# A change to a kernel

A Trainium2 kernel in raw Bass. Each change is traced through the code before it is run; then its result is given, and at the end why.

## The inputs

From the reference program:

~~~python
kernel_name = 'mk_adaln_attn_ffn_d1_seqx_r8_7fd052'
~~~

The reference program's inputs, by name, type and shape:

~~~text
x: float32 [8, 128, 256]
itok_B_0_6: int32 [8]
itok_Bx257_0_4111: int32 [8, 257]
itok_B_37_3939: int32 [8]
L0_cond_W: float32 [256, 256]
L0_cond_A: float32 [8, 16, 256]
L0_cond_Bm: float32 [8, 256, 16]
L0_cond_scalings: float32 [8]
L0_attn_W_in: float32 [8224, 256]
L0_attn_W_out: float32 [256, 2048]
L0_attn_gamma: float32 [2048]
L0_attn_beta: float32 [2048]
L0_attn_D: float32 [32, 64]
L0_cond2_Wq: float32 [256, 256]
L0_cond2_Wk: float32 [128, 256]
L0_cond2_Wv: float32 [128, 256]
L0_cond2_Wo: float32 [256, 256]
L0_cond2_q_norm_scale: float32 [32]
L0_cond2_k_norm_scale: float32 [32]
L0_cond2_k_blocks: float32 [4112, 4, 16, 32]
L0_cond2_v_blocks: float32 [4112, 4, 16, 32]
L0_ffn_w1: float32 [1024, 256]
L0_ffn_w2: float32 [256, 1024]
~~~

## The kernel

This version passes the check below. Parts that the changes do not touch are left out, as marked.

~~~python
from contextlib import ExitStack
import concourse.bass as bass
from concourse import mybir
F32 = mybir.dt.float32
F32R = mybir.dt.float32r
BF16 = mybir.dt.bfloat16
I32 = mybir.dt.int32
ALU = mybir.AluOpType
ACT = mybir.ActivationFunctionType
AX = mybir.AxisListType
P = 128
B, T, DM = 8, 128, 256
TOK = B * T
HALF = TOK // 2
KD = DM // P
H, HP = 32, 64
DI = H * HP
NG = 8
GH = H // NG
GW = GH * HP
FT = DI // P
WC = DM + 4
NP = B // 2
PT = 2 * T
RANK_ALL = 128
AH, AG, HD = 8, 4, 32
QK = (AH + AG) * HD
QL = 4
QW = AH * HD
KV = 2 * AG * HD
NBLK, BLK = 257, 16
CACHE_ROWS = 16 * NBLK * BLK
WIN = 128
NKEY = 2 * WIN
FF = 1024
FFT = FF // P
LN_EPS, RMS_EPS, Q_EPS = 1e-5, 1e-6, 1e-5
MAGIC = 12582912.0
NEG = -1.0e30
SM_SCALE = 1.0 / 16.0
TWO_PI = 6.283185307179586
TURN = (6.28125, 0.0019350051879882812, 3.019916050561733e-07)
PI_SAFE = 3.1415925
SKIP = 4096.0
SLOTS, LEAD = 17, 8
WROTE = SLOTS - LEAD
TROW = NBLK + LEAD
C_ID, C_EYE, C_JM, C_INV, C_P, C_AD, C_TAB, C_SLOT = 0, 128, 1152, 1408, 1424, 1425, 1426, 1434
C_ORD, C_N = 1434 + SLOTS, 1434 + SLOTS + B
class Count:
    def __init__(self):
        self.base, self.turn, self.per, self.k = 0, None, 0, 0
    def next(self):
        self.k += 1
        return self.now()
    def now(self):
        return self.base + self.k if self.turn is None else self.turn * self.per + (self.base + self.k)
    def enter(self, turn, per):
        self.base, self.turn, self.per, self.k = self.base + self.k, turn, per, 0
    def leave(self, turns):
        assert self.k == self.per, (self.k, self.per)
        self.base, self.turn, self.k = self.base + self.per * turns, None, 0
def build(nc, d, out):
    ctx = ExitStack()
    with ctx:
        def sb(name, shape, dt=F32, where=ctx):
            return where.enter_context(nc.sbuf_tensor(name, shape, dt))
        def sem(name):
            return ctx.enter_context(nc.semaphore(name))
        def sems(names):
            return [sem("s_" + name) for name in names.split()]
        dec_d = nc.dram_tensor("dec_scratch", [H, B, T], F32).ap()
        new_d = nc.dram_tensor("newkv_scratch", [TOK, KV], F32).ap()
# ... lines 74 to 145 left out
        s_wout, s_x1, s_x1t, s_x1e = sems("wout x1 x1t x1e")
        s_qkv, s_sq, s_v, s_msq, s_rms, s_qn, s_rot, s_qk, s_qr = sems("qkv sq v msq rms qn rot qk qr")
        s_q, s_qsq, s_qmsq, s_qrms, s_qqn, s_qrot = sems("q qsq qmsq qrms qqn qrot")
        s_qt, s_qte, s_qlo = sems("qt qte qlo")
        s_kt, s_kte, s_klo, s_sc, s_max, s_nb, s_exp = sems("kt kte klo sc max nb exp")
# ... lines 151 to 154 left out
        bank = ctx.enter_context(nc.psum_tensor("bank", [P, 8, 512], F32))
# ... lines 156 to 158 left out
        def sb1(name, shape, dt=F32):
            return sb(name, shape, dt, phase1)
# ... lines 161 to 198 left out
        kq_hi = sb("kq_hi", [P, 2, 512], F32R)
        kq_lo = sb("kq_lo", [P, 2, 512], F32R)
# ... lines 201 to 204 left out
        x1T = sb("x1T", [P, B, KD, P])
# ... lines 206 to 225 left out
        mx = sb("mx", [P, 2, AH])
        nb = sb("nb", [P, 2, AH])
# ... lines 228 to 257 left out
        def qkv_bank(n):
            return bank[:, 3 if n == B - 1 else 7, :]
        def first_head(n):
            return 0 if n < QL else AH
        def products_before(n):
            return 4 * min(n, QL) + 2 * max(n - QL, 0)
        block = ctx.enter_context(nc.Block())
        def mixer_over(eng):
            eng.wait_ge(s_y, NG * NP + 2)
            eng.wait_ge(s_gate, NG * NP + 2)
            eng.wait_ge(s_sz, NG * NP + 1)
            eng.wait_ge(s_x, NG * NP + 1)
            eng.wait_ge(s_wxz, NG)
# ... lines 271 to 323 left out
        def _(pool):
# ... lines 325 to 334 left out
            def slots_read():
                pool.wait_ge(s_taddr, 1)
                for b in range(B):
                    nc.gpsimd.indirect_dma_start(wtab[:, b, :], None, d["tables"],
                                                 bass.IndirectOffsetOnAxis(ap=taddr[:, b:b + 1], axis=0),
                                                 bounds_check=B * TROW - 1, oob_is_err=False).then_inc(s_wtab, 16)
            def cache_rows():
# ... lines 342 to 348 left out
                nc.gpsimd.tensor_tensor(chosen, key[:].unsqueeze(3).broadcast_to([P, 2, B, SLOTS]),
                                        slot_no.unsqueeze(1).unsqueeze(1).broadcast_to([P, 2, B, SLOTS]),
                                        ALU.subtract).then_inc(s_slot, 1)
                pool.wait_ge(s_slot, step.next())
                nc.gpsimd.tensor_scalar(chosen, chosen, 0.0, None, ALU.is_equal).then_inc(s_slot, 1)
# ... lines 354 to 371 left out
            def written_spans():
# ... lines 373 to 383 left out
                pool.wait_ge(s_slot, step.next())
                nc.gpsimd.tensor_tensor(key_or[:], key_or[:], key_lo[:], ALU.subtract).then_inc(s_slot, 1)
                pool.wait_ge(s_slot, step.next())
                nc.gpsimd.tensor_tensor(key_or[:], key_or[:], kv15[:].unsqueeze(2).broadcast_to([P, B, WROTE]),
                                        ALU.subtract).then_inc(s_slot, 1)
                pool.wait_ge(s_slot, step.next())
                nc.gpsimd.tensor_tensor(key_or[:], key_or[:], first_order.unsqueeze(2).broadcast_to([P, B, WROTE]),
# ... lines 391 to 396 left out
            def mixed(pairs):
                pool.wait_ge(s_y, pairs + 2)
            def winners(hf):
                def spans(x):
                    return x[:].rearrange("p b n -> p (b n)").unsqueeze(1).broadcast_to([P, B, B * WROTE])
# ... lines 402 to 404 left out
                mixed(4 + 4 * hf)
                nc.gpsimd.tensor_tensor(inside, at, spans(key_lo), ALU.subtract).then_inc(s_slot, 1)
                pool.wait_ge(s_slot, step.next())
                nc.gpsimd.tensor_scalar(inside, inside, 0.0, None, ALU.is_ge).then_inc(s_slot, 1)
                step.next()
                mixed(5 + 4 * hf)
                nc.gpsimd.tensor_tensor(below, at, spans(key_hi), ALU.subtract).then_inc(s_slot, 1)
                pool.wait_ge(s_slot, step.next())
                nc.gpsimd.tensor_scalar(below, below, 0.0, None, ALU.is_lt).then_inc(s_slot, 1)
# ... lines 414 to 437 left out
            def shifted(half):
                pool.wait_ge(s_wb, 1)
                pool.wait_ge(s_xin[half], 16)
                of = x1[:, half * NP:(half + 1) * NP, :]
                nc.gpsimd.tensor_tensor(of, of, rows[:, 1, :].unsqueeze(1).broadcast_to([P, NP, DM]), ALU.add).then_inc(s_xb, 1)
            def cached(b):
                nc.gpsimd.indirect_dma_start(kv_old[:, b, :], None, d["cache"],
                                             bass.IndirectOffsetOnAxis(ap=keyi[:, 0, b:b + 1], axis=0),
                                             bounds_check=CACHE_ROWS - 1, oob_is_err=False).then_inc(s_old, 16)
            shifted(0)
            for n in range(B):
# ... lines 449 to 460 left out
                for t, dst in enumerate((tsin, tcos)):
                    for a, (lo, heads) in enumerate(((0, AH), (QW, AG))):
                        if a or n < QL:
                            nc.gpsimd.tensor_tensor(
# ... lines 465 to 467 left out
                                ALU.mult).then_inc(s_rot, 1)
            def query_products(m):
                pool.wait_ge(s_qqn, m - QL + 1)
                pool.wait_ge(s_qr, 2 * m - 2)
                for t, dst in enumerate((tsin, tcos)):
                    nc.gpsimd.tensor_tensor(
                        dst[:, m % 2, 0:QW].rearrange("p (h e) -> p h e", e=HD),
                        qn[:, m % 2, 0:QW].rearrange("p (h e) -> p h e", e=HD),
                        rot[:, t, m, 0, :, :].rearrange("p u i -> p (u i)").unsqueeze(1).broadcast_to([P, AH, HD]),
                        ALU.mult).then_inc(s_qrot, 1)
            def written(b):
                for hf, dst in enumerate((kv_old, kv_new)):
                    nc.gpsimd.indirect_dma_start(dst[:, b, :], None, new_d,
                                                 bass.IndirectOffsetOnAxis(ap=wini[:, hf, b:b + 1], axis=0),
                                                 bounds_check=TOK - 1, oob_is_err=False).then_inc(s_kv[b], 16)
            pool.wait_ge(s_win, 1)
            query_products(QL)
            query_products(QL + 1)
            pool.wait_ge(s_newd[0], 16 * B // 2)
            pool.wait_ge(s_newd[1], 16 * B // 2)
            pool.wait_ge(s_old, 16 * B)
            for n in range(B):
                written(n)
                if n in (1, 2):
                    query_products(QL + 1 + n)
        @block.scalar
        def _(act):
            for u in range(4):
                m, half = u % 2, u // 2
                act.wait_ge(s_h0, u + 1)
                nc.scalar.copy(h0hi[:, m, half * HALF:(half + 1) * HALF], bank[:, 2 + u, :]).then_inc(s_h0hi, 1)
            for half in range(2):
                act.wait_ge(s_alog, half + 1)
# ... lines 501 to 506 left out
            def evict(g, n, u):
                m, half = u % 4, u // 4
                act.wait_ge(s_proj, g * 16 + (n * 16 + u + 17))
                nc.scalar.copy(bcT[:, m, half * HALF:(half + 1) * HALF], bank[:, u % 2, :]).then_inc(s_bc, 1)
            def high_bc(g):
                act.wait_ge(s_wbc_in, g * 16 + 32)
                act.wait_ge(s_proj, g * 16 + 24)
                nc.scalar.copy(wbc_hi[:], wbc[:]).then_inc(s_wbh, 1)
            def high_xz(g):
                act.wait_ge(s_wxz_in, g * 16 + 32)
                act.wait_ge(s_proj, g * 16 + 32)
                nc.scalar.copy(wxz_hi[:], wxz[:]).then_inc(s_wxh, 1)
            def skip(g, p):
                if p == 0:
                    act.wait_ge(s_dnow, g + 1)
                act.wait_ge(s_dx, g * NP + p + 1)
                act.wait_ge(s_y_free, g * NP + p + 1)
                for i in range(2):
                    of = nc.scalar.activation(xd[:, p % 2, i * PT:(i + 1) * PT], bank[:, 7, i * PT:(i + 1) * PT], ACT.Identity,
                                              scale=dnow[:, i:i + 1])
                of.then_inc(s_xd, 1)
            def squared(g, p):
                act.wait_ge(s_gate, g * NP + p + 3)
                act.wait_ge(s_sqs, g * NP + p + 3)
                nc.scalar.activation(ysq[:, p % 2, :].rearrange("p (i n) -> p i n", i=2),
                                     y_T[:, bass.ds(g * 2, 2), p * PT:(p + 1) * PT], ACT.Square).then_inc(s_ysq, 1)
            def group(g, more):
                for p in range(NP):
# ... lines 535 to 540 left out
                    act.wait_ge(s_proj, g * 16 + 2 * p + 26)
                    nc.scalar.copy(x_sb[:, p % 2, :], bank[:, 0, :]).then_inc(s_x, 1)
                    if p:
                        skip(g, p - 1)
# ... lines 545 to 569 left out
            mixer_over(act)
            nc.scalar.copy(rows[:].rearrange("p a n -> p (a n)"), bank[:, 1, :]).then_inc(s_wb, 1)
            def deviation(n):
                act.wait_ge(s_var, n + 1)
                nc.scalar.activation(std[:, n:n + 1], nvar[:, n:n + 1], ACT.Sqrt, scale=-1.0).then_inc(s_std, 1)
            def squares(n):
                s = n % 2
                act.wait_ge(s_qkv, n + 1)
                if n >= 2:
                    act.wait_ge(s_msq, n - 1)
                    act.wait_ge(s_newd[s], 16 * (n // 2))
                h0 = first_head(n)
                nc.scalar.activation(sq[:, s, h0 * HD:QK], qkv_bank(n)[:, h0 * HD:QK], ACT.Square).then_inc(s_sq, 1)
                nc.scalar.copy(kvrow[:, s, P:2 * P], qkv_bank(n)[:, QK:512]).then_inc(s_v, 1)
                act.wait_ge(s_msq, n + 1)
                nc.scalar.activation(rms[:, s, h0:AH + AG], msq[:, s, h0:AH + AG], ACT.Sqrt).then_inc(s_rms, 1)
            def query_squares(m):
                s = m % 2
                act.wait_ge(s_q, m - QL + 1)
                if m >= QL + 2:
                    act.wait_ge(s_qmsq, m - QL - 1)
                nc.scalar.activation(sq[:, s, 0:QW], bank[:, m, 0:QW], ACT.Square).then_inc(s_qsq, 1)
                act.wait_ge(s_qmsq, m - QL + 1)
                nc.scalar.activation(rms[:, s, 0:AH], msq[:, s, 0:AH], ACT.Sqrt).then_inc(s_qrms, 1)
            def weights_squared(a):
                w, w_in = ((w1, s_w1in), (w2, s_w2in))[a]
                act.wait_ge(w_in, 16)
                if a:
                    act.wait_ge(s_wss, 1)
                nc.scalar.activation(wr[:, a, :], w, ACT.Square, accum_out=wss[:, a:a + 1]).then_inc(s_wss, 1)
            act.wait_ge(s_ang, 1)
            nc.scalar.activation(trig[:].rearrange("p a b i -> p (a b i)"), rc.rearrange("p a b i -> p (a b i)"),
                                 ACT.Sin).then_inc(s_sin, 1)
            for n in range(B):
                deviation(n)
                if n:
                    squares(n - 1)
                if n == B - 1:
                    for m in range(2):
                        act.wait_ge(s_qt, m + 1)
                        nc.scalar.copy(kq_hi[:, m, 2 * P:4 * P], bank[:, 1 + m, 0:2 * P]).then_inc(s_qte, 1)
                act.wait_ge(s_x1t, n + 1)
                nc.scalar.copy(x1T[:, n, :, :].rearrange("p k n -> p (k n)"), bank[:, 6, 0:DM]).then_inc(s_x1e, 1)
                if n in (1, 2):
                    weights_squared(n - 1)
                if n == 3:
                    act.wait_ge(s_wms, 1)
                    nc.scalar.activation(wsq[:], wms[:], ACT.Sqrt).then_inc(s_wsqrt, 1)
                if n in (4, 5):
                    w = (w1, w2)[n - 4]
                    act.wait_ge(s_wr, 1)
                    act.wait_ge(s_ones, 3)
                    nc.scalar.activation(wr[:, n - 4, :], w, ACT.Identity, bias=magic[:, 0:1],
                                         scale=wrms[:, n - 4:n - 3]).then_inc(s_wq, 1)
                if n in (5, 6):
                    act.wait_ge(s_wclip, n - 4)
                    if n == 6:
                        act.wait_ge(s_ss, NP)
                    nc.scalar.activation((w1q, w2q)[n - 5][:].rearrange("p k n -> p (k n)"), wr[:, n - 5, :], ACT.Identity,
                                         bias=magic[:, 1:2]).then_inc(s_wq, 1)
            squares(B - 1)
            for m in range(QL, B):
                query_squares(m)
            def exps(n):
                s = n % 2
                act.wait_ge(s_nb, n + 1)
                if n >= 2:
                    act.wait_ge(s_o, 2 * n - 2)
                for h in range(AH):
                    sl = slice(h * NKEY, (h + 1) * NKEY)
                    nc.scalar.activation(nwt[:, s, sl], nwt[:, s, sl], ACT.Exp, bias=nb[:, s, h:h + 1], scale=SM_SCALE,
                                         accum_out=esum[:, s, h:h + 1]).then_inc(s_exp, 1)
            def keys_out(n):
                act.wait_ge(s_kt, n + 1)
                if n >= 2:
                    act.wait_ge(s_sc, 4 * n - 4)
                w = 2 * P if n < 2 else 4 * P
                nc.scalar.copy(kq_hi[:, n % 2, 0:w], bank[:, 0, 0:w]).then_inc(s_kte, 1)
            def probabilities_out(n, q0, q1):
                for q in range(q0, q1):
                    act.wait_ge(s_pt, 4 * n + q + 1)
                    if n >= 2:
                        act.wait_ge(s_pv, n - 1)
                    nc.scalar.copy(tr[:, n % 2, q * 512:(q + 1) * 512], bank[:, 5 + q % 2, :]).then_inc(s_pte, 1)
            keys_out(0)
            keys_out(1)
            exps(0)
            for n in range(B + 3):
                s = n % 2
                if 0 <= n - 2 < B:
                    act.wait_ge(s_xt, n - 1)
                    if n >= 4:
                        act.wait_ge(s_h, n - 3)
                    nc.scalar.copy(xqT[:, s, :, :].rearrange("p k n -> p (k n)"),
                                   bank[:, 7, 0:P].bitcast(BF16)).then_inc(s_xte, 1)
                if 0 <= n - 1 < B:
                    act.wait_ge(s_ot, n)
                    if n >= 3:
                        act.wait_ge(s_ao, n - 2)
                    nc.scalar.copy(oT[:, 1 - s, :, :].rearrange("p k n -> p (k n)"), bank[:, 0, 0:DM]).then_inc(s_ote, 1)
                if n < B:
                    probabilities_out(n, 0, 2)
                if n + 2 < B:
                    keys_out(n + 2)
                if 0 <= n - 1 < B:
                    act.wait_ge(s_ao, n)
                    if n >= 3:
                        act.wait_ge(s_xq, 2 * n - 4)
                    nc.scalar.copy(ao_sb[:, 1 - s, :], bank[:, 7, 0:DM]).then_inc(s_aoe, 1)
                if n < B:
                    probabilities_out(n, 2, 4)
# ... lines 681 to 689 left out
        def _(dve):
# ... lines 691 to 708 left out
            def adapted(half):
                dve.wait_ge(s_xa, half + 1)
                nc.vector.tensor_tensor(
                    xam[:, half * HALF:(half + 1) * HALF].rearrange("r (b t) -> r b t", t=T),
                    bank[:, half, :].rearrange("r (b t) -> r b t", t=T),
                    amask[:, half * 4:half * 4 + 4].unsqueeze(2).broadcast_to([P, 4, T]), ALU.mult).then_inc(s_xam, 1)
            def low_part(u):
                m, half = u % 2, u // 2
                sl = slice(half * HALF, (half + 1) * HALF)
                dve.wait_ge(s_h0hi, u + 1)
                nc.vector.tensor_tensor(h0lo[:, m, sl], bank[:, 2 + u, :], h0hi[:, m, sl].bitcast(F32),
                                        ALU.subtract).then_inc(s_h0lo, 1)
            def beta_rows(c0, c1):
                for c in range(c0, c1):
                    if c == 0:
                        dve.wait_ge(s_mid, 32)
                        nc.vector.tensor_scalar(bw[:], woutT[:, 0, 0:DM], gam[:, 1, 0:1], None,
                                                ALU.mult).then_inc(s_bw, 1)
                    else:
                        dve.wait_ge(s_bw, c)
                        nc.vector.scalar_tensor_tensor(bw[:], woutT[:, c, 0:DM], gam[:, 1, c:c + 1], bw[:], ALU.mult,
                                                       ALU.add).then_inc(s_bw, 1)
# ... lines 731 to 733 left out
            dve.wait_ge(s_dve, step.next())
            nc.vector.tensor_tensor(wa_lo[:], wa, wa_hi[:].bitcast(F32), ALU.subtract).then_inc(s_wa, 1)
            adapted(1)
            low_part(0)
# ... lines 738 to 771 left out
            def scans(g, n, p0, p1):
                for p in range(p0, p1):
                    dve.wait_ge(s_dec_in[p], g * 16 + (n * 16 + 16))
                    of = dec[:, p, :, :].rearrange("p h n -> p (h n)")
                    nc.vector.tensor_tensor_scan(of, of, eye, 0.0, ALU.mult, ALU.add).then_inc(s_scan, 1)
            def skip_scale(g, n):
                dve.wait_ge(s_xd, g * NP + (n * NP + 1))
                nc.vector.tensor_copy(dnow[:], dcol[:, bass.ds(g * 2 + 2 * n, 2)]).then_inc(s_dnow, 1)
            def low_bc(g):
                dve.wait_ge(s_wbh, g + 1)
                nc.vector.tensor_tensor(wbc_lo[:], wbc[:], wbc_hi[:].bitcast(F32), ALU.subtract).then_inc(s_wbc, 1)
            def low_xz(g):
                dve.wait_ge(s_wxh, g + 1)
                nc.vector.tensor_tensor(wxz_lo[:], wxz[:], wxz_hi[:].bitcast(F32), ALU.subtract).then_inc(s_wxz, 1)
            def group(g, more, beside=lambda p: None):
                def products(p):
                    s = p % 2
                    dve.wait_ge(s_y, g * NP + p + 1)
                    dve.wait_ge(s_scan, g * NP + p + 1)
                    dve.wait_ge(s_cb, g * NP + p + 1)
                    for k in range(2):
                        nc.vector.tensor_tensor(
                            gT[:, s, k, :, :].rearrange("s (i e) t -> s e i t", e=2),
                            bank[:, 2 + 2 * s:4 + 2 * s, k * PT:(k + 1) * PT].rearrange("s e (i t) -> s e i t", t=T),
                            dec[:, p, :, k * T:(k + 1) * T].rearrange("s (i e) t -> s e i t", e=2),
                            ALU.mult).then_inc(s_g, 1)
                def finish(p):
                    s = p % 2
                    dve.wait_ge(s_xd, g * NP + p + 2)
                    dve.wait_ge(s_y, g * NP + p + 3)
                    dve.wait_ge(s_gate, g * NP + p + 2)
                    nc.vector.tensor_tensor(ysum[:], bank[:, 6, :], xd[:, s, :], ALU.add).then_inc(s_y_free, 1)
                    dve.wait_ge(s_sz, g * NP + p + 2)
                    dve.wait_ge(s_y_free, g * NP + p + 3)
                    nc.vector.tensor_tensor(y_T[:, bass.ds(g * 2, 2), p * PT:(p + 1) * PT],
                                            ysum[:].rearrange("p (i n) -> p i n", i=2),
                                            sz[:, s, :].rearrange("p (i n) -> p i n", i=2), ALU.mult).then_inc(s_gate, 1)
                def squares_added(p):
                    dve.wait_ge(s_ysq, g * NP + p + 1)
                    dve.wait_ge(s_sqs, g * NP + p + 1)
                    nc.vector.tensor_tensor(sqs[:, p, :], sqs[:, p, :], ysq[:, p % 2, :], ALU.add).then_inc(s_sqs, 1)
# ... lines 813 to 835 left out
            def rows_written(p):
                if p == 1:
                    dve.wait_ge(s_write, 2)
                    for hf in range(2):
                        nc.vector.tensor_reduce(win[:, hf, :], written_by[hf], AX.X, ALU.max).then_inc(s_dve, 1)
                        step.next()
                    dve.wait_ge(s_dve, step.now())
                    nc.vector.tensor_scalar(wz[:], win[:], 0.0, SKIP, ALU.is_equal, ALU.mult).then_inc(s_dve, 1)
                    dve.wait_ge(s_dve, step.next())
                    nc.vector.scalar_tensor_tensor(wini[:], win[:], -1.0, wz[:], ALU.add, ALU.add).then_inc(s_win, 1)
# ... lines 846 to 855 left out
            def normed(n):
# ... lines 857 to 863 left out
                nc.vector.scalar_tensor_tensor(nvar[:, col], mu[:, col], mu[:, col], msn[:, col], ALU.mult,
                                               ALU.subtract).then_inc(s_var, 1)
                dve.wait_ge(s_std, n + 1)
                nc.vector.reciprocal(rstd[:, col], std[:, col]).then_inc(s_dve, 1)
# ... lines 868 to 874 left out
            def angles():
# ... lines 876 to 884 left out
                dve.wait_ge(s_dve, step.next())
                nc.vector.tensor_scalar(kk, ks, MAGIC, None, ALU.subtract).then_inc(s_dve, 1)
                dve.wait_ge(s_dve, step.next())
                for a in range(2):
# ... lines 889 to 914 left out
            def qk_norm(n):
                s = n % 2
                if n >= 2:
                    dve.wait_ge(s_rms, n - 1)
                dve.wait_ge(s_sq, n + 1)
                hs, heads = slice(first_head(n), AH + AG), AH + AG - first_head(n)
                cols = slice(first_head(n) * HD, QK)
                nc.vector.tensor_reduce(ss[:, s, hs], sq[:, s, cols].rearrange("p (h e) -> p h e", e=HD), AX.X,
                                        ALU.add).then_inc(s_dve, 1)
                dve.wait_ge(s_dve, step.next())
                nc.vector.tensor_scalar(msq[:, s, hs], ss[:, s, hs], 1.0 / HD, RMS_EPS, ALU.mult,
                                        ALU.add).then_inc(s_msq, 1)
                dve.wait_ge(s_rms, n + 1)
                nc.vector.reciprocal(rinv[:, s, hs], rms[:, s, hs]).then_inc(s_dve, 1)
                dve.wait_ge(s_v, n + 1)
                dve.wait_ge(s_dve, step.next())
                if n >= 2:
                    dve.wait_ge(s_rot, products_before(n - 1))
                nc.vector.tensor_tensor(qn[:, s, cols].rearrange("p (h e) -> p h e", e=HD),
                                        qkv_bank(n)[:, cols].rearrange("p (h e) -> p h e", e=HD),
                                        rinv[:, s, hs].unsqueeze(2).broadcast_to([P, heads, HD]), ALU.mult).then_inc(s_qn, 1)
            def query_norm(m):
                s = m % 2
                dve.wait_ge(s_qsq, m - QL + 1)
                nc.vector.tensor_reduce(ss[:, s, 0:AH], sq[:, s, 0:QW].rearrange("p (h e) -> p h e", e=HD), AX.X,
                                        ALU.add).then_inc(s_dve, 1)
                dve.wait_ge(s_dve, step.next())
                nc.vector.tensor_scalar(msq[:, s, 0:AH], ss[:, s, 0:AH], 1.0 / HD, RMS_EPS, ALU.mult, ALU.add).then_inc(s_qmsq, 1)
                dve.wait_ge(s_qrms, m - QL + 1)
                nc.vector.reciprocal(rinv[:, s, 0:AH], rms[:, s, 0:AH]).then_inc(s_dve, 1)
                dve.wait_ge(s_dve, step.next())
                if m >= QL + 2:
                    dve.wait_ge(s_qrot, 2 * (m - QL) - 2)
                nc.vector.tensor_tensor(qn[:, s, 0:QW].rearrange("p (h e) -> p h e", e=HD),
                                        bank[:, m, 0:QW].rearrange("p (h e) -> p h e", e=HD),
                                        rinv[:, s, 0:AH].unsqueeze(2).broadcast_to([P, AH, HD]), ALU.mult).then_inc(s_qqn, 1)
            def rotate_keys(n):
                s = n % 2
                if n >= 2:
                    dve.wait_ge(s_newd[s], 16 * (n // 2))
                sin3 = tsin[:, s, :].rearrange("p (h u i) -> p h u i", u=2, i=16)
                cos3 = tcos[:, s, :].rearrange("p (h u i) -> p h u i", u=2, i=16)
                k3 = kvrow[:, s, 0:P].rearrange("p (h u i) -> p h u i", u=2, i=16)
                for u, op in ((0, ALU.subtract), (1, ALU.add)):
                    nc.vector.tensor_tensor(k3[:, :, u, :], cos3[:, AH:, u, :], sin3[:, AH:, 1 - u, :], op).then_inc(s_qk, 1)
            def rotate_queries(n):
                s = n % 2
                if n >= QL:
                    dve.wait_ge(s_qrot, 2 * (n - QL) + 2)
                sin3 = tsin[:, s, :].rearrange("p (h u i) -> p h u i", u=2, i=16)
                cos3 = tcos[:, s, :].rearrange("p (h u i) -> p h u i", u=2, i=16)
                q3 = q_all[:, n, :].rearrange("p (h u i) -> p h u i", u=2, i=16)
                for u, op in ((0, ALU.subtract), (1, ALU.add)):
                    nc.vector.tensor_tensor(q3[:, :, u, :], cos3[:, 0:AH, u, :], sin3[:, 0:AH, 1 - u, :], op).then_inc(s_qr, 1)
            angles()
            for n in range(B):
# ... lines 971 to 990 left out
                    nc.vector.tensor_tensor(wn[:], wn2[:], wsq[:], ALU.add).then_inc(s_dve, 1)
                    dve.wait_ge(s_dve, step.next())
                    nc.vector.tensor_scalar(irms[:], wn[:], 0.5, None, ALU.mult).then_inc(s_dve, 1)
                    dve.wait_ge(s_dve, step.next())
                    nc.vector.reciprocal(wrms[:], irms[:]).then_inc(s_wr, 1)
                if n in (5, 6):
                    dve.wait_ge(s_wq, 1 if n == 5 else 2)
                    nc.vector.tensor_scalar(wr[:, n - 5, :], wr[:, n - 5, :], MAGIC - 1.0, MAGIC + 1.0, ALU.max,
                                            ALU.min).then_inc(s_wclip, 1)
            for m in range(2):
                dve.wait_ge(s_qte, m + 1)
                nc.vector.tensor_tensor(kq_lo[:, m, 2 * P:4 * P], bank[:, 1 + m, 0:2 * P],
                                        kq_hi[:, m, 2 * P:4 * P].bitcast(F32), ALU.subtract).then_inc(s_qlo, 1)
            dve.wait_ge(s_rot, products_before(B - 1))
            rotate_keys(B - 2)
            qk_norm(B - 1)
            m = (B - 1) % 2
            dve.wait_ge(s_qn, B)
            for t, dst in enumerate((tsin, tcos)):
                nc.vector.tensor_tensor(
                    dst[:, m, QW:].rearrange("p (h e) -> p h e", e=HD), qn[:, m, QW:].rearrange("p (h e) -> p h e", e=HD),
                    rot[:, t, B - 1, 1, :, :].rearrange("p u i -> p (u i)").unsqueeze(1).broadcast_to([P, AG, HD]),
                    ALU.mult).then_inc(s_dve, 1)
                step.next()
            dve.wait_ge(s_dve, step.now())
            rotate_keys(B - 1)
            query_norm(QL)
            query_norm(QL + 1)
            rotate_queries(QL)
            query_norm(QL + 2)
            rotate_queries(QL + 1)
            query_norm(QL + 3)
            nc.vector.tensor_copy(identb[:], ident).then_inc(s_qall, 1)
            def masked(n):
                s = n % 2
                if n >= 2:
                    dve.wait_ge(s_max, 8 * n - 8)
                nc.vector.tensor_scalar(maskb[:, s, :], jm, thr[:, n:n + 1], NEG, ALU.is_lt,
                                        ALU.mult).then_inc(s_dve, 1)
                dve.wait_ge(s_dve, step.next())
                if n >= 2:
                    dve.wait_ge(s_pt, 4 * n - 4)
                    dve.wait_ge(s_nb, n - 1)
                for h in range(AH):
                    dve.wait_ge(s_sc, 4 * n + h // 2 + 1)
                    nc.vector.tensor_tensor_reduce(
                        out=nwt[:, s, h * NKEY:(h + 1) * NKEY], in0=bank[:, 1 + h // 2, (h % 2) * NKEY:(h % 2 + 1) * NKEY],
                        in1=maskb[:, s, :], scale=1.0, scalar=NEG, op0=ALU.add, op1=ALU.max,
                        accum_out=mx[:, s, h:h + 1]).then_inc(s_max, 1)
                dve.wait_ge(s_max, 8 * n + 8)
                if n >= 2:
                    dve.wait_ge(s_exp, 8 * n - 8)
                nc.vector.tensor_scalar(nb[:, s, :], mx[:, s, :], -SM_SCALE, None, ALU.mult).then_inc(s_nb, 1)
            def low_keys(n):
                w = 2 * P if n < 2 else 4 * P
                dve.wait_ge(s_kte, n + 1)
                if n >= 2:
                    dve.wait_ge(s_sc, 4 * n - 4)
                nc.vector.tensor_tensor(kq_lo[:, n % 2, 0:w], bank[:, 0, 0:w], kq_hi[:, n % 2, 0:w].bitcast(F32),
                                        ALU.subtract).then_inc(s_klo, 1)
            def quantised(src, dst, rounded, which, n, done):
                nc.vector.tensor_reduce(amax[:, which, n:n + 1], src, AX.X, ALU.max, apply_absolute_value=True).then_inc(s_dve, 1)
# ... lines 1053 to 1057 left out
                step.next()
                nc.vector.tensor_tensor(back[:, which, n:n + 1], amax[:, which, n:n + 1], irms[:, which:which + 1],
                                        ALU.mult).then_inc(s_dve, 1)
                dve.wait_ge(s_dve, step.next())
                nc.vector.tensor_scalar(rounded, src, qscale[:, which, n:n + 1], MAGIC, ALU.mult,
                                        ALU.add).then_inc(done, 1)
                dve.wait_ge(done, 2 * n + 1)
                nc.vector.tensor_scalar(dst, rounded, MAGIC, None, ALU.subtract).then_inc(done, 1)
            dve.wait_ge(s_wq, 4)
            low_keys(0)
            masked(0)
            low_keys(1)
            rotate_queries(QL + 2)
            rotate_queries(QL + 3)
            for n in range(B + 4):
                s = n % 2
                if 0 <= n - 1 < B:
                    m, t = n - 1, 1 - s
                    dve.wait_ge(s_exp, 8 * m + 8)
                    if m >= 2:
                        dve.wait_ge(s_o, 2 * m - 2)
                    nc.vector.reciprocal(ersum[:, t, :], esum[:, t, :]).then_inc(s_dve, 1)
                    dve.wait_ge(s_dve, step.next())
# ... lines 1081 to 1119 left out
        def _(pe):
            pe.sem_inc(s_proj, 16)
            pe.sem_inc(s_y, 2)
            for half in range(2):
                hs = slice(half * HALF, (half + 1) * HALF)
                pe.wait_ge(s_xT1, 16) if half else pe.wait_ge(s_front, 16)
                for k in range(KD):
                    if half == 0:
# ... lines 1128 to 1195 left out
                def inputs(p):
                    if p:
                        pe.wait_ge(s_x, g * NP + p + 1)
                    for b in range(2):
                        to, ts = bank[:, 0, b * GW:(b + 1) * GW], slice((2 * p + b) * T, (2 * p + b + 1) * T)
                        for k in range(KD):
                            nc.tensor.matmul(to, h0hi[:, k, ts], wxz_hi[:, k, 0:GW], start=k == 0, stop=False)
                            nc.tensor.matmul(to, h0hi[:, k, ts], wxz_lo[:, k, 0:GW], start=False, stop=False)
                            last = nc.tensor.matmul(to, h0lo[:, k, ts], wxz_hi[:, k, 0:GW], start=False, stop=k == KD - 1)
                    last.then_inc(s_proj, 1)
# ... lines 1206 to 1241 left out
            def project(n, c0, c1):
                if c0 == 0:
                    if n >= 2:
                        pe.wait_ge(s_x1, n - 1)
                    pe.wait_ge(s_gate, (NG - 1) * NP + 2)
                for c in range(c0, c1):
                    if c == FT - 2:
                        pe.wait_ge(s_gate, (NG - 1) * NP + n // 2 + 3)
                    last = nc.tensor.matmul(bank[:, 4 + n % 2, 0:DM + 1], y_T[:, c, n * T:(n + 1) * T], woutT[:, c, 0:DM + 1],
                                            start=c == 0, stop=c == FT - 1)
                if c1 == FT:
                    last.then_inc(s_wout, 1)
            def square_sum(n):
                pe.wait_ge(s_sqs, NG * NP + n // 2 + 1)
                for i in range(2):
                    at = i * PT + n % 2 * T
                    last = nc.tensor.matmul(bank[:, n % 2 * 3, 0:1], sqs[:, n // 2, at:at + T], ones[:, 0:1], start=i == 0, stop=i == 1)
                last.then_inc(s_ss, 1)
            def turned(n):
                pe.wait_ge(s_x1, n + 1)
                if n:
                    pe.wait_ge(s_x1e, n)
                for k in range(KD):
                    last = nc.tensor.transpose(bank[:, 6, k * P:(k + 1) * P], x1[:, n, k * P:(k + 1) * P], ident)
                last.then_inc(s_x1t, 1)
            def queries(n):
                for c in range(2):
                    last = nc.tensor.transpose(bank[:, 1 + n, c * P:(c + 1) * P], q_all[:, n, c * P:(c + 1) * P], ident)
                last.then_inc(s_qt, 1)
            def qkv(n):
                pe.wait_ge(s_x1e, n + 1)
                if 0 < n < B - 1:
                    pe.wait_ge(s_qn, n)
                cols = slice(first_head(n) * HD, 512)
                for k in range(KD):
                    last = nc.tensor.matmul(qkv_bank(n)[:, cols], x1T[:, n, k, :], wqkv[:, k, cols],
                                            start=k == 0, stop=k == KD - 1)
                last.then_inc(s_qkv, 1)
            def query_rows(m):
                if m == QL + 1:
                    pe.wait_ge(s_x1, B)
                if m == QL + 2:
                    pe.wait_ge(s_x1e, B)
                if m == QL + 3:
                    pe.wait_ge(s_qn, B - 1)
                for k in range(KD):
                    last = nc.tensor.matmul(bank[:, m, 0:QW], x1T[:, m, k, :], wqkv[:, k, 0:QW], start=k == 0, stop=k == KD - 1)
                last.then_inc(s_q, 1)
# ... lines 1290 to 1316 left out
            def keys(n):
                pe.wait_ge(s_kv[n], 32)
                if n:
                    pe.wait_ge(s_klo, n)
                if n >= 3:
                    pe.wait_ge(s_ote, n - 2)
                if n >= 2:
                    pe.wait_ge(s_qr, 2 * n + 2)
                both = (kv_old[:, n, 0:P], kv_new[:, n, 0:P], q_all[:, n, 0:P], q_all[:, n, P:2 * P])
                for c, src in enumerate(both[0:2] if n < 2 else both):
                    last = nc.tensor.transpose(bank[:, 0, c * P:(c + 1) * P], src, ident)
                last.then_inc(s_kt, 1)
            def scores(n):
                s = n % 2
                pe.wait_ge(s_klo, n + 1)
                if n < 2:
                    pe.wait_ge(s_qlo, n + 1)
                for e in range(2):
                    for part, (q, k) in enumerate(((kq_hi, kq_hi), (kq_hi, kq_lo), (kq_lo, kq_hi))):
                        for g in range(AG):
                            if n and e == 0 and part == 0:
                                pe.wait_ge(s_max, 8 * n - 8 + 2 * g + 2)
                                if n >= 4 and g == 2:
                                    pe.wait_ge(s_gelu, n - 3)
                            rows = slice(g * HD, (g + 1) * HD)
                            last = nc.tensor.matmul(bank[:, 1 + g, e * NKEY:(e + 1) * NKEY],
                                                    q[rows, s, (2 + e) * P:(3 + e) * P], k[rows, s, 0:NKEY],
                                                    start=part == 0, stop=part == 2)
                            if e == 1 and part == 2:
                                last.then_inc(s_sc, 1)
            def attended(n):
                pe.wait_ge(s_o, 2 * n + 2)
                pe.wait_ge(s_klo, min(n + 3, B) if n + 2 < B else B)
                if n >= 3:
                    pe.wait_ge(s_fin, n - 2)
                for k in range(KD):
                    last = nc.tensor.transpose(bank[:, 0, k * P:(k + 1) * P], o_sb[:, n % 2, k * P:(k + 1) * P], ident)
                last.then_inc(s_ot, 1)
            pe.wait_ge(s_qn, B)
            pe.wait_ge(s_qqn, B - QL)
            pe.wait_ge(s_qall, 1)
            keys(0)
            scores(0)
            keys(1)
            pe.wait_ge(s_wo_in, 16)
            pe.wait_ge(s_wq, 4)
            def ffn_input(m):
                pe.wait_ge(s_xq, 2 * m + 2)
                pe.wait_ge(s_o, 2 * min(m + 2, B))
                for k in range(KD):
                    last = nc.tensor.transpose(bank[:, 7, k * 64:(k + 1) * 64].bitcast(BF16), xq[:, m, k * P:(k + 1) * P], identb[:])
                last.then_inc(s_xt, 1)
            def probabilities(n, q0, q1):
                for q in range(q0, q1):
                    pe.wait_ge(s_exp, 8 * n + 2 * q + 2)
                    if n == 0 and q < 2:
                        pe.wait_ge(s_x1, B)
                        pe.wait_ge(s_x1e, B)
                    else:
                        pe.wait_ge(s_pte, 4 * n + q - 1)
                        if q == 1 and n >= 4:
                            pe.wait_ge(s_gte, n - 3)
                    for c in range(4 * q, 4 * q + 4):
                        last = nc.tensor.transpose(bank[:, 5 + q % 2, (c % 4) * P:(c % 4 + 1) * P],
                                                   nwt[:, n % 2, c * P:(c + 1) * P], ident)
                    last.then_inc(s_pt, 1)
            def attention_out(m):
                pe.wait_ge(s_ote, m + 1)
                if m:
                    pe.wait_ge(s_xte, m)
                else:
                    pe.wait_ge(s_o, 2)
                for k in range(KD):
                    last = nc.tensor.matmul(bank[:, 7, 0:DM], oT[:, m % 2, k, :], woT[:, k, :],
                                            start=k == 0, stop=k == KD - 1)
                last.then_inc(s_ao, 1)
            def hidden(m):
                pe.wait_ge(s_xte, m + 1)
                pe.wait_ge(s_max, 8 * min(m + 4, B))
                for c in range(2):
                    for k in range(KD):
                        last = nc.tensor.matmul(bank[:, 3 + c, :], xqT[:, m % 2, k, :], w1q[:, k, c * 512:(c + 1) * 512],
                                                start=k == 0, stop=k == KD - 1)
                last.then_inc(s_h, 1)
            def rounded(m):
                pe.wait_ge(s_gq, 2 * m + 2)
                pe.wait_ge(s_pte, 4 * min(m + 4, B))
                for c in range(FFT):
                    last = nc.tensor.transpose(bank[:, 6, c * 64:(c + 1) * 64].bitcast(BF16),
                                               gq[:, m % 2, c * P:(c + 1) * P], identb[:])
                last.then_inc(s_gt, 1)
            def weighted(n):
                pe.wait_ge(s_pte, 4 * n + 4)
                if n:
                    pe.wait_ge(s_aoe, n)
                for h in range(AH):
                    vs = slice(P + h // 4 * 2 * HD, P + (h // 4 + 1) * 2 * HD)
                    for hf, v in enumerate((kv_old, kv_new)):
                        last = nc.tensor.matmul(bank[:, 7, h * 2 * HD:(h + 1) * 2 * HD],
                                                tr[:, n % 2, (2 * h + hf) * P:(2 * h + hf + 1) * P],
                                                v[:, n, vs], start=hf == 0, stop=hf == 1)
                last.then_inc(s_pv, 1)
            def ffn_output(m):
                pe.wait_ge(s_gte, m + 1)
                pe.wait_ge(s_klo, min(m + 6, B))
                pe.wait_ge(s_ote, min(m + 3, B))
                for c in range(FFT):
                    last = nc.tensor.matmul(bank[:, 0, 0:DM], gqT[:, m % 2, c * P:(c + 1) * P], w2q[:, c, :],
                                            start=c == 0, stop=c == FFT - 1)
                last.then_inc(s_f, 1)
# ... lines 1427 to 1449 left out
def _layout(i):
# ... lines 1451 to 1457 left out
    con[:, C_EYE:C_EYE + 1024] = np.tile(np.eye(P), 8)
# ... lines 1459 to 1467 left out
    def kt(w):
        return c(w.T.reshape(w.shape[1] // P, P, w.shape[0]).transpose(1, 0, 2))
    w_in = i["L0_attn_W_in"]
    parts = [w_in[q * DI:(q + 1) * DI].reshape(NG, GW, DM) for q in range(4)]
    return {
# ... lines 1473 to 1480 left out
        "wa": kt(np.tile(w_in[4 * DI:], (4, 1))),
# ... lines 1482 to 1497 left out
def kernel(**inputs):
    import numpy as np
    import concourse.bacc as bacc
    from concourse.bass_utils import run_bass_kernel_spmd as run
    arrays = _layout({k: np.asarray(v) for k, v in inputs.items()})
    nc = bacc.Bacc("TRN2", target_bir_lowering=False, num_devices=1)
    d = {n: nc.dram_tensor(f"in_{n}", a.shape, mybir.dt.from_np(a.dtype), kind="ExternalInput").ap() for n, a in arrays.items()}
    out = nc.dram_tensor("out_x", (B, T, DM), F32, kind="ExternalOutput").ap()
    build(nc, d, out)
    r = run(nc, [{f"in_{n}": a for n, a in arrays.items()}], core_ids=[0])
    return r.results[0]["out_x"]
~~~

## The check

Each version is built for the chip and then run in the instruction-level simulator with its race detector on. The run must end, and the outputs must be finite and agree with the reference within bounds. A version can fail by a data race, a semaphore race, a deadlock, NaN or inf, wrong values, a read of memory that it has not written, or a refusal by the build. The simulator fills memory that was never written with NaN and refuses most reads of bytes that still belong to an earlier tile.

## Change 1, to the kernel above

~~~diff
--- before.py
+++ after.py
@@ -481,13 +481,14 @@
                                                  bass.IndirectOffsetOnAxis(ap=wini[:, hf, b:b + 1], axis=0),
                                                  bounds_check=TOK - 1, oob_is_err=False).then_inc(s_kv[b], 16)
             pool.wait_ge(s_win, 1)
-            query_products(QL)
-            query_products(QL + 1)
             pool.wait_ge(s_newd[0], 16 * B // 2)
             pool.wait_ge(s_newd[1], 16 * B // 2)
             pool.wait_ge(s_old, 16 * B)
             for n in range(B):
                 written(n)
+                if n == 0:
+                    query_products(QL)
+                    query_products(QL + 1)
                 if n in (1, 2):
                     query_products(QL + 1 + n)
         @block.scalar
@@ -604,12 +605,12 @@
                 deviation(n)
                 if n:
                     squares(n - 1)
+                act.wait_ge(s_x1t, n + 1)
+                nc.scalar.copy(x1T[:, n, :, :].rearrange("p k n -> p (k n)"), bank[:, 6, 0:DM]).then_inc(s_x1e, 1)
                 if n == B - 1:
                     for m in range(2):
                         act.wait_ge(s_qt, m + 1)
                         nc.scalar.copy(kq_hi[:, m, 2 * P:4 * P], bank[:, 1 + m, 0:2 * P]).then_inc(s_qte, 1)
-                act.wait_ge(s_x1t, n + 1)
-                nc.scalar.copy(x1T[:, n, :, :].rearrange("p k n -> p (k n)"), bank[:, 6, 0:DM]).then_inc(s_x1e, 1)
                 if n in (1, 2):
                     weights_squared(n - 1)
                 if n == 3:
@@ -628,14 +629,16 @@
                     nc.scalar.activation((w1q, w2q)[n - 5][:].rearrange("p k n -> p (k n)"), wr[:, n - 5, :], ACT.Identity,
                                          bias=magic[:, 1:2]).then_inc(s_wq, 1)
             squares(B - 1)
-            for m in range(QL, B):
+            for m in range(QL, B - 1):
                 query_squares(m)
             def exps(n):
                 s = n % 2
-                act.wait_ge(s_nb, n + 1)
+                act.wait_ge(s_nb, n + 2 if n else 1)
                 if n >= 2:
                     act.wait_ge(s_o, 2 * n - 2)
                 for h in range(AH):
+                    if n == 0 and h == AH // 2:
+                        act.wait_ge(s_nb, 2)
                     sl = slice(h * NKEY, (h + 1) * NKEY)
                     nc.scalar.activation(nwt[:, s, sl], nwt[:, s, sl], ACT.Exp, bias=nb[:, s, h:h + 1], scale=SM_SCALE,
                                          accum_out=esum[:, s, h:h + 1]).then_inc(s_exp, 1)
@@ -652,6 +655,7 @@
                         act.wait_ge(s_pv, n - 1)
                     nc.scalar.copy(tr[:, n % 2, q * 512:(q + 1) * 512], bank[:, 5 + q % 2, :]).then_inc(s_pte, 1)
             keys_out(0)
+            query_squares(B - 1)
             keys_out(1)
             exps(0)
             for n in range(B + 3):
@@ -997,10 +1001,6 @@
                     dve.wait_ge(s_wq, 1 if n == 5 else 2)
                     nc.vector.tensor_scalar(wr[:, n - 5, :], wr[:, n - 5, :], MAGIC - 1.0, MAGIC + 1.0, ALU.max,
                                             ALU.min).then_inc(s_wclip, 1)
-            for m in range(2):
-                dve.wait_ge(s_qte, m + 1)
-                nc.vector.tensor_tensor(kq_lo[:, m, 2 * P:4 * P], bank[:, 1 + m, 0:2 * P],
-                                        kq_hi[:, m, 2 * P:4 * P].bitcast(F32), ALU.subtract).then_inc(s_qlo, 1)
             dve.wait_ge(s_rot, products_before(B - 1))
             rotate_keys(B - 2)
             qk_norm(B - 1)
@@ -1016,10 +1016,10 @@
             rotate_keys(B - 1)
             query_norm(QL)
             query_norm(QL + 1)
-            rotate_queries(QL)
-            query_norm(QL + 2)
-            rotate_queries(QL + 1)
-            query_norm(QL + 3)
+            for m in range(2):
+                dve.wait_ge(s_qte, m + 1)
+                nc.vector.tensor_tensor(kq_lo[:, m, 2 * P:4 * P], bank[:, 1 + m, 0:2 * P],
+                                        kq_hi[:, m, 2 * P:4 * P].bitcast(F32), ALU.subtract).then_inc(s_qlo, 1)
             nc.vector.tensor_copy(identb[:], ident).then_inc(s_qall, 1)
             def masked(n):
                 s = n % 2
@@ -1030,17 +1030,21 @@
                 dve.wait_ge(s_dve, step.next())
                 if n >= 2:
                     dve.wait_ge(s_pt, 4 * n - 4)
-                    dve.wait_ge(s_nb, n - 1)
+                    dve.wait_ge(s_nb, n)
                 for h in range(AH):
                     dve.wait_ge(s_sc, 4 * n + h // 2 + 1)
                     nc.vector.tensor_tensor_reduce(
                         out=nwt[:, s, h * NKEY:(h + 1) * NKEY], in0=bank[:, 1 + h // 2, (h % 2) * NKEY:(h % 2 + 1) * NKEY],
                         in1=maskb[:, s, :], scale=1.0, scalar=NEG, op0=ALU.add, op1=ALU.max,
                         accum_out=mx[:, s, h:h + 1]).then_inc(s_max, 1)
+                    if n == 0 and h == AH // 2 - 1:
+                        dve.wait_ge(s_max, AH // 2)
+                        nc.vector.tensor_scalar(nb[:, 0, 0:AH // 2], mx[:, 0, 0:AH // 2], -SM_SCALE, None, ALU.mult).then_inc(s_nb, 1)
                 dve.wait_ge(s_max, 8 * n + 8)
                 if n >= 2:
                     dve.wait_ge(s_exp, 8 * n - 8)
-                nc.vector.tensor_scalar(nb[:, s, :], mx[:, s, :], -SM_SCALE, None, ALU.mult).then_inc(s_nb, 1)
+                h0 = 0 if n else AH // 2
+                nc.vector.tensor_scalar(nb[:, s, h0:AH], mx[:, s, h0:AH], -SM_SCALE, None, ALU.mult).then_inc(s_nb, 1)
             def low_keys(n):
                 w = 2 * P if n < 2 else 4 * P
                 dve.wait_ge(s_kte, n + 1)
@@ -1064,11 +1068,14 @@
                 dve.wait_ge(done, 2 * n + 1)
                 nc.vector.tensor_scalar(dst, rounded, MAGIC, None, ALU.subtract).then_inc(done, 1)
             dve.wait_ge(s_wq, 4)
+            rotate_queries(QL)
+            query_norm(QL + 2)
             low_keys(0)
+            query_norm(QL + 3)
             masked(0)
             low_keys(1)
-            rotate_queries(QL + 2)
-            rotate_queries(QL + 3)
+            for m in range(QL + 1, B):
+                rotate_queries(m)
             for n in range(B + 4):
                 s = n % 2
                 if 0 <= n - 1 < B:
@@ -1329,8 +1336,8 @@
             def scores(n):
                 s = n % 2
                 pe.wait_ge(s_klo, n + 1)
-                if n < 2:
-                    pe.wait_ge(s_qlo, n + 1)
+                if n == 0:
+                    pe.wait_ge(s_qlo, 2)
                 for e in range(2):
                     for part, (q, k) in enumerate(((kq_hi, kq_hi), (kq_hi, kq_lo), (kq_lo, kq_hi))):
                         for g in range(AG):
@@ -1353,7 +1360,7 @@
                     last = nc.tensor.transpose(bank[:, 0, k * P:(k + 1) * P], o_sb[:, n % 2, k * P:(k + 1) * P], ident)
                 last.then_inc(s_ot, 1)
             pe.wait_ge(s_qn, B)
-            pe.wait_ge(s_qqn, B - QL)
+            pe.wait_ge(s_qqn, 1)
             pe.wait_ge(s_qall, 1)
             keys(0)
             scores(0)
@@ -1372,6 +1379,7 @@
                     if n == 0 and q < 2:
                         pe.wait_ge(s_x1, B)
                         pe.wait_ge(s_x1e, B)
+                        pe.wait_ge(s_qqn, q + 2)
                     else:
                         pe.wait_ge(s_pte, 4 * n + q - 1)
                         if q == 1 and n >= 4:
@@ -1409,6 +1417,8 @@
                 pe.wait_ge(s_pte, 4 * n + 4)
                 if n:
                     pe.wait_ge(s_aoe, n)
+                else:
+                    pe.wait_ge(s_qqn, B - QL)
                 for h in range(AH):
                     vs = slice(P + h // 4 * 2 * HD, P + (h // 4 + 1) * 2 * HD)
                     for hf, v in enumerate((kv_old, kv_new)):
~~~

### Trace

1. The hunks, in order.
 - Pool tail: `query_products(QL)` and `(QL + 1)` move from before the `s_newd`/`s_old` waits to after `written(0)`. This touches tsin, tcos, qn, `s_qrot`.
 - ACT loop: the x1T copy (bank 6, `s_x1e`) goes ahead of the two kq_hi copies (banks 1, 2, `s_qte`) at n = 7.
 - ACT tail: `query_squares(7)` (bank 7) moves after `keys_out(0)`. `exps` waits `s_nb` n+2, or 1 and then 2 for n = 0.
 - DVE: the kq_lo query halves (banks 1, 2, `s_qlo`) move after `query_norm(QL + 1)`; `rotate_queries(4..7)` and `query_norm(6, 7)` are reordered around `low_keys(0)`/`masked(0)`.
 - `masked`: nb for n = 0 is made in two halves, so `s_nb` gains one increment; the guard becomes n.
 - PE: `scores(0)` waits `s_qlo` 2 and `scores(1)` has no such wait; the entry wait on `s_qqn` falls from 4 to 1; `probabilities(0, q<2)` waits q+2 and `weighted(0)` waits 4.

2. Pool order. `written(0)` now precedes the products, so the Pool first needs 64 on each `s_newd`. Those stores need `rotate_keys(7)` on DVE. Could DVE need `s_qrot` before that? Before `rotate_keys(B - 1)` the printed DVE code waits `s_rot`, `s_qn`, `s_rms` and the like. `query_norm(4)` and `(5)` have m < QL+2 = 6, so they skip the `s_qrot` wait. The first `s_qrot` wait is `rotate_queries(QL)`, after the moved block. No cycle there.
 `query_products(4)` waits `s_qqn` 1 and `s_qr` 6; `(5)` waits 2 and 8. `rotate_queries(0..3)` give `s_qr` 8 if they run in the earlier loop. Those call lines are left out, but the loop lies before this code and is unaltered.

3. ACT x1T swap. At n = 7 ACT waits `s_x1t` 8, copies, increments `s_x1e` to 8, and only then waits `s_qt`. Could someone have used `s_x1e` 8 as proof that kq_hi was copied? The printed waits on `s_x1e` B are `query_rows(QL + 2)`, for bank 6, and `probabilities(0, q<2)`, for banks 5 and 6; neither touches banks 1 or 2. `scores(0)` writes banks 1 and 2 behind `s_qlo`, which itself follows `s_qte`. Could PE be blocked before `queries`? The PE call order is in lines 1290 to 1316, left out; however, releasing `s_x1e` earlier removes a condition from PE, while the added condition on `s_qte` is `s_x1t` 8. `turned(7)` needs `s_x1` 8 and `s_x1e` 7, both independent of `s_qte`: DVE used to wait `s_qte` only after its loop.

4. The kq_lo block. It reads `bank[:, 1 + m, 0:2 * P]` later than before. Who may overwrite banks 1 and 2 meanwhile? `square_sum` uses banks 0 and 3, `qkv(7)` bank 3, `query_rows` banks 4 to 7, `keys(0)` bank 0. Only `scores` writes banks 1 and 2. `scores(0)` waits `s_qlo` 2, so both reads finished; PE goes in order, so `scores(1)`, whose operand kq_lo slot 1 also came with `s_qlo` 2, is behind the same wait. The `low_keys(0)` and `low_keys(1)` writes are columns 0:256, disjoint from 256:512.

5. DVE, ACT, Pool and PE, run together from the moved block.
 - ACT: `squares(7)`, then `query_squares(4, 5, 6)`. DVE: `query_norm(4)` (`s_qqn` 1), `(5)` (2), kq_lo, identb (`s_qall` 1), `s_wq` 4, `rotate_queries(4)` on `s_qrot` 2.
 - The Pool reaches `query_products(4)` after `written(0)`, giving 2, then 4 from `(5)`.
 - DVE `query_norm(6)`: `s_qsq` 3 from ACT. ACT's slot-0 guard is `s_qmsq` 1, then it waits `s_qmsq` 3, which this call gives; DVE needs `s_qrms` 3 and `s_qrot` 2·2−2 = 2. `s_qqn` becomes 3.
 - PE: `s_qn` 8, `s_qqn` 1, `s_qall` 1, `s_kv[0]` 32 admit `keys(0)`. ACT, free after `query_squares(6)`, does `keys_out(0)` (`s_kte` 1); DVE `low_keys(0)` (`s_klo` 1).
 - ACT `query_squares(7)`: `s_q` 4 and `s_qmsq` 2, then it waits `s_qmsq` 4. DVE's next call is `query_norm(7)`, needing `s_qsq` 4, `s_qrms` 4, `s_qrot` 4. All available; `s_qqn` 4.
 - PE `scores(0)` gives `s_sc` 4, then `keys(1)` on `s_kv[1]` (`written(1)` follows `query_products(5)`) and `s_klo` 1. ACT `keys_out(1)` needs `s_kt` 2 and nothing of `masked(0)`. DVE `masked(0)`, `low_keys(1)` on `s_kte` 2.
 - `rotate_queries(5)` needs `s_qrot` 4. `rotate_queries(6)` needs 6: `query_products(6)` needs `s_qqn` 3, `s_qr` 10, which `rotate_queries(4)` brought. `rotate_queries(7)` needs 8: `query_products(7)` needs `s_qqn` 4, `s_qr` 12 from `rotate_queries(5)`. The chain ends.

6. Slots. Does a product overwrite tsin too early? `query_products(6)` writes slot 0 columns 0:256 after `s_qr` 10, so after `rotate_queries(4)`; `(7)` writes slot 1 after 12. qn slot 0 is rewritten by `query_norm(6)` after `s_qrot` 2, slot 1 by `(7)` after 4, past the Pool reads. sq slot 1 is rewritten by `query_squares(7)` after `s_qmsq` 2, which follows the reduce that read it. Each rms, msq and rinv reuse lies behind the same `s_qrms`/`s_qmsq` pair. The `step.next()` calls move with their own `s_dve` increments, so the numbers stay aligned.

7. PSUM with the weaker entry wait. Query rows sit in banks 4 to 7 until `s_qqn` 1 to 4; the ACT squares precede through `s_qsq`.
 - `scores(0)`, g = 3, writes bank 4: entry `s_qqn` 1 covers it. Bank 3 held `qkv(7)`: `s_qn` 8 covers it, ACT's copy included since qk_norm waits `s_v`.
 - `probabilities(0, 0)` writes bank 5, waiting 2; q = 1 writes bank 6, waiting 3. q = 2 and 3 reuse those through `s_pte`.
 - Bank 7: is anyone ahead of `weighted(0)`? `attention_out(0)` needs `s_ote` 1, from `attended(0)`, and `s_o` 2; `ffn_input(0)` needs `s_xq` 2. These are later stages of the output. `weighted(0)` waits 4. The PE loop order is left out, lines 1427 to 1449, but these inputs cannot exist before the weighted product.
 The PSUM page of the Trainium skill says two engines on one bank × quadrant at once is an error; every pair above has a semaphore between it.

8. `s_nb`. masked(0) gives 1 after heads 0..3, 2 after heads 4..7; masked(n) leaves n+2. The first half waits `s_max` 4, so mx[0:4] is complete: the VectorE page of the Trainium skill asks for that wait on a same-engine read-after-write. `exps(0)` starts at 1, reads nb and nwt for heads 0..3; at h == 4 it waits 2. Meanwhile DVE writes nwt heads 4..7 and mx 4:8, disjoint columns. `exps(1)` waits 3, the value after masked(1); `exps(7)` waits 9, the total.
 `masked(n)` waits `s_nb` n: n = 2 gives 2, masked(0) whole; n = 7 gives 7, masked(5). nb slot 0 is rewritten after `s_exp` 8. The two increments come from one engine, separated by the `s_max` 8 wait, so wait 1 can only be met first by the first half. Does nb get all eight columns? 0:4 and `h0` = 4 onward for n = 0, 0:8 after. Fully written before reads.

9. Consumers of `exps(0)` starting sooner: `probabilities(0, q)` needs `s_exp` 2q+2 and reads nwt columns of heads 2q, 2q+1. Those heads are exponentiated by then. Lines 1081 to 1119 of the DVE loop are left out; any `s_nb` or `s_qlo` wait there is not shown. The printed ones all match.

10. Weighing. No new operand has an illegal shape, and no cycle was found. The riskiest access is PE writing banks 5 to 7 while the query normalisation is still going on; `pe.wait_ge(s_qqn, q + 2)` and `pe.wait_ge(s_qqn, B - QL)` close it. The forecast is that the version should pass, the residual doubt being the unseen loop order.

Verdict before the run: it passes the check (chance of passing: 88 in 100).

### Result

The version passed the check. It also gave the right result on a Trainium2 chip.

## Why change 1 passed

A near version deadlocked:

~~~text
DeadlockException: Deadlock detected!
simulate(): machine quiescent with 10 timeline(s) still parked — deadlock:
  Core 0: DVE waits for ACT, ACT waits for DVE.
  The program has branches, so an instruction said to be still to come may never run.
  Core 0: DVE is stuck at I-2013 (TensorTensor, kernel.py:1052): s_kte (Sem216) is 0 and must be >= 1. ACT I-902 (TensorCopy, kernel.py:650) would add 1, but comes 4 instructions after I-895, where ACT is stuck; 7 more instructions would add to it.
[cut]
~~~

From that version to this one:

~~~diff
--- before.py
+++ after.py
@@ -630,5 +630,5 @@
                                          bias=magic[:, 1:2]).then_inc(s_wq, 1)
             squares(B - 1)
-            for m in range(QL, B):
+            for m in range(QL, B - 1):
                 query_squares(m)
             def exps(n):
@@ -656,4 +656,5 @@
                     nc.scalar.copy(tr[:, n % 2, q * 512:(q + 1) * 512], bank[:, 5 + q % 2, :]).then_inc(s_pte, 1)
             keys_out(0)
+            query_squares(B - 1)
             keys_out(1)
             exps(0)
@@ -1069,12 +1070,11 @@
             dve.wait_ge(s_wq, 4)
             rotate_queries(QL)
+            query_norm(QL + 2)
             low_keys(0)
-            query_norm(QL + 2)
+            query_norm(QL + 3)
             masked(0)
             low_keys(1)
-            rotate_queries(QL + 1)
-            query_norm(QL + 3)
-            rotate_queries(QL + 2)
-            rotate_queries(QL + 3)
+            for m in range(QL + 1, B):
+                rotate_queries(m)
             for n in range(B + 4):
                 s = n % 2
@@ -1337,6 +1337,6 @@
                 s = n % 2
                 pe.wait_ge(s_klo, n + 1)
-                if n < 2:
-                    pe.wait_ge(s_qlo, n + 1)
+                if n == 0:
+                    pe.wait_ge(s_qlo, 2)
                 for e in range(2):
                     for part, (q, k) in enumerate(((kq_hi, kq_hi), (kq_hi, kq_lo), (kq_lo, kq_hi))):
@@ -1361,5 +1361,5 @@
                 last.then_inc(s_ot, 1)
             pe.wait_ge(s_qn, B)
-            pe.wait_ge(s_qqn, B - QL)
+            pe.wait_ge(s_qqn, 1)
             pe.wait_ge(s_qall, 1)
             keys(0)
@@ -1380,4 +1380,5 @@
                         pe.wait_ge(s_x1, B)
                         pe.wait_ge(s_x1e, B)
+                        pe.wait_ge(s_qqn, q + 2)
                     else:
                         pe.wait_ge(s_pte, 4 * n + q - 1)
@@ -1417,4 +1418,6 @@
                 if n:
                     pe.wait_ge(s_aoe, n)
+                else:
+                    pe.wait_ge(s_qqn, B - QL)
                 for h in range(AH):
                     vs = slice(P + h // 4 * 2 * HD, P + (h // 4 + 1) * 2 * HD)
~~~

The easiest place to break is the loop among ACT, DVE and PE around `low_keys(0)`. ACT makes `s_kte` 1 in `keys_out(0)`, and each `query_squares(m)` waits for `s_qmsq` from DVE's `query_norm(m)`.

In the near version ACT ran all four `query_squares` before `keys_out(0)`, while DVE put `low_keys(0)` ahead of `query_norm(QL + 2)`. The message has DVE at a TensorTensor needing `s_kte` 1 and ACT parked 4 instructions before the TensorCopy that would add it. Likely ACT is in `query_squares(6)`, waiting for `s_qmsq` 3, which only the later `query_norm(6)` gives.

A second obstacle was there too (not run alone): PE waited `pe.wait_ge(s_qqn, B - QL)`, 4, before `keys(0)`, but `query_norm(7)` came after `masked(0)`.

Here `query_norm(QL + 2)` precedes `low_keys(0)`, `query_squares(B - 1)` follows `keys_out(0)`, and `query_norm(QL + 3)` follows `low_keys(0)`. PE enters `keys(0)` at `s_qqn` 1. Banks 5, 6 and 7 stay guarded by `pe.wait_ge(s_qqn, q + 2)` and, in `weighted(0)`, `pe.wait_ge(s_qqn, B - QL)`.

The deciding rule comes from the code: on in-order queues, each wait's increment must not sit behind that wait through another engine. The message confirms the cycle.

The trace in hindsight. The forecast was right. Step 5 decided it, walking the `s_qmsq`, `s_kte`, `s_klo` and `s_qrot` chain to its end; step 7 closed the PSUM reuse that the lower entry wait opened.

Step 3 is false where it says "The printed waits on `s_x1e` B are `query_rows(QL + 2)`, for bank 6, and `probabilities(0, q<2)`": `qkv(7)` also waits `s_x1e` 7 + 1 = 8. It writes bank 3, so the conclusion stands.

Steps 2, 3, 7 and 9 rested partly on left-out call order or loop lines; the pass settles that none of them blocks or races in the simulator.

To carry over. When work is moved across engines to start a stage sooner, walk every engine's queue in order and check that each wait's increment is not behind that wait through another engine. When one entry wait is lowered, check each PSUM bank it guarded for a replacement wait.
